# A change to a kernel

A Trainium2 kernel in raw Bass. Each change is traced through the code before it is run; then its result is given, and at the end why.

## The inputs

The reference program's inputs, by name, type and shape:

~~~text
L0_attn_x: float32 [2, 2048, 256]
L0_attn_ln_g: float32 [256]
L0_attn_ln_b: float32 [256]
L0_attn_W_in: float32 [256, 1024]
L0_attn_conv_w: float32 [512, 1, 4]
L0_attn_conv_b: float32 [512]
L0_attn_W_b: float32 [512, 16]
L0_attn_W_c: float32 [512, 16]
L0_attn_W_delta: float32 [512, 512]
L0_attn_b_delta: float32 [512]
L0_attn_log_A: float32 [512, 16]
L0_attn_Dp: float32 [512]
L0_attn_W_out: float32 [512, 256]
L0_ffn_rW1: float32 [256, 512]
L0_ffn_rb1: float32 [512]
L0_ffn_rW2: float32 [512, 4]
L0_ffn_rb2: float32 [4]
L0_ffn_We1: float32 [4, 256, 1024]
L0_ffn_be1: float32 [4, 1024]
L0_ffn_We2: float32 [4, 1024, 256]
L0_ffn_be2: float32 [4, 256]
L1_attn_Wq: float32 [256, 256]
L1_attn_bq: float32 [256]
L1_attn_Wk: float32 [256, 256]
L1_attn_bk: float32 [256]
L1_attn_Wv: float32 [256, 256]
L1_attn_bv: float32 [256]
L1_attn_Wo: float32 [256, 256]
L1_attn_bo: float32 [256]
L1_attn_Wqs: float32 [3, 16]
L1_attn_bqs: float32 [3]
L1_attn_Wks: float32 [3, 16]
L1_attn_bks: float32 [3]
L1_attn_Wvs: float32 [3, 16]
L1_attn_bvs: float32 [3]
L1_attn_temp: float32 []
L1_ffn_W1: float32 [256, 1024]
L1_ffn_b1: float32 [1024]
L1_ffn_W2: float32 [1024, 256]
L1_ffn_b2: float32 [256]
~~~

## The kernel

This version passes the check below. Parts that the changes do not touch are left out, as marked.

~~~python
from contextlib import ExitStack
import numpy as np
import concourse.bass as bass
from concourse import mybir
F32 = mybir.dt.float32
BF16 = mybir.dt.bfloat16
I32 = mybir.dt.int32
ALU = mybir.AluOpType
ACT = mybir.ActivationFunctionType
AX = mybir.AxisListType
P = 128
B, L, D = 2, 2048, 256
TOK = B * L
CH = 512
NCH = TOK // CH
CB = L // CH
# ... lines 17 to 19 left out
DB = DI // P
NS = 16
# ... lines 22 to 25 left out
NH = 16
HD = D // NH
# ... lines 28 to 36 left out
def at_least(engine, semaphore, value):
    if not (isinstance(value, int) and value <= 0):
        engine.wait_ge(semaphore, value)
def wait_alone(engine, passed, semaphore, value):
    at_least(engine, semaphore, value)
    engine.sem_inc(passed, 1)
def layer_norm(nc, dve, steps, c, src, dst, tmp, passed):
    done = [0]
    def step(last, alone=False):
# ... lines 46 to 51 left out
    stats, mv, ve, half, seed, r, t = tmp
    n = src.shape[1]
    for i in range(n):
        last = nc.vector.bn_stats(stats[:, i, :], src[:, i, :])
    step(last, alone=True)
    for i in range(n):
        last = nc.vector.bn_aggr(mv[:, i, :], stats[:, i, :])
# ... lines 59 to 63 left out
    for _ in range(3):
# ... lines 65 to 68 left out
        last = nc.vector.tensor_scalar(dst[:, i, :], src[:, i, :], mv[:, i, 0:1], r[:, i:i + 1],
                                       ALU.subtract, ALU.mult)
    step(last)
    assert done[0] == LN_STEPS
def norm_stats(nc, dve, steps, c, src, tmp, passed):
# ... lines 74 to 76 left out
        last = nc.vector.bn_stats(stats[:, i, :], src[:, i, :])
    last.then_inc(steps, 1)
    wait_alone(dve, passed, steps, c * NORM_STEPS + 1)
    for i in range(n):
        last = nc.vector.bn_aggr(mv[:, i, :], stats[:, i, :])
    last.then_inc(steps, 1)
def norm_apply(nc, done, src, dst, tmp):
    r, shift = tmp[5], tmp[6]
    for i in range(src.shape[1]):
        last = nc.scalar.activation(dst[:, i, :], src[:, i, :], ACT.Identity, scale=r[:, i:i + 1],
                                    bias=shift[:, i:i + 1])
    last.then_inc(done, 1)
def ln_buffers(sb, name):
    return (sb(name + "_stats", [P, TT, 6])[:], sb(name + "_mv", [P, TT, 2])[:],
# ... lines 91 to 109 stand in the diff
        w_bc3 = sb("w_bc3", [P, DB, 3 * 2 * NS])
        w_out = sb("w_out", [P, DB, D])
        cols = sb("cols", [P, a["cols"].shape[1]])
# ... lines 113 to 123 left out
        bqs = sb("bqs", [CX2, NH])
# ... lines 125 to 127 left out
            return cols[:, k:k + 1]
        xn_tok = sb("xn_tok", [P, TT, D])
# ... lines 130 to 145 stand in the diff
        sel = sb("sel", [6 * NS, 2 * NS], BF16)
        state = sb("state", [P, NS, DB])
# ... lines 148 to 175 left out
        ps = ctx.enter_context(nc.psum_tensor("ps1", [P, 8, CH], F32))
# ... lines 177 to 183 left out
        s = {n: sem(n) for n in names}
        side_full = [sem(f"side_full{b}") for b in range(len(SIDE))]
# ... lines 186 to 193 left out
        use = {key: i for i, key in enumerate(order)}
# ... lines 195 to 236 left out
        def _(sp):
# ... lines 238 to 266 left out
            def store_v(c):
                tok = bass.ds(c * CH, CH)
                for pair in range(2):
                    wait_read(sp, c, ("v_tok", pair))
                    sp.sem_inc(s["passed_sp"], 1)
                sp.dma_start(scr["v"][tok, :].rearrange("(s p) n -> p s n", p=P), v_tok)\
                    .then_inc(s["v_stored"], 16)
            def store_parts(c, i, name):
                wait_alone(sp, s["passed_sp"], s["parts_steps"], c * 8 + 4 * i + 4)
                for m in range(KD):
                    rows = bass.ds((c // CB) * D + m * P, P)
                    sp.dma_start(scr[name][rows, bass.ds(c % CB, 1), :, :].rearrange("p o i t -> p (o i) t"),
                                 parts[:, :, m, :]).then_inc(s[name + "_stored"], 16)
            def store_kb(c):
                wait_alone(sp, s["passed_sp"], s["kb_steps"], c * 5 + 5)
                sp.dma_start(scr["kb"][bass.ds((c // CB) * NH, NH), bass.ds(c % CB, 1), :, :]
                             .rearrange("p o i t -> p (o i) t"), kb_parts[:]).then_inc(s["kb_stored"], 16)
            def iteration(i):
                f, m, q = i + 1, i - 1, i - 2
                for n in range(NS):
# ... lines 287 to 295 left out
                        store_x2(q)
                    if n == 4 and inside(q):
# ... lines 298 to 303 stand in the diff
                        load_w1(m, 2 + (n - 8) // 2)
                    if n == 9 and inside(q):
# ... lines 306 to 315 left out
                        load_w2(i, 0)
                    if n == 15 and inside(f):
# ... lines 318 to 323 stand in the diff
            for t, name in mamba_loads[4:]:
                sp.dma_start(t[:], a[name]).then_inc(s["w_mamba"], 16)
            for t, name in moe_loads:
                sp.dma_start(t[:], a[name]).then_inc(s["w_moe"], 16)
            for t, src in moe_rows:
                sp.dma_start(t, src.partition_broadcast(P)).then_inc(s["w_moe"], 16)
# ... lines 330 to 333 left out
            for name, n in (("x2", 1), ("v", 1), ("q", 2), ("k", 2), ("kb", 1)):
                sp.wait_ge(s[name + "_stored"], 16 * n * chunks)
# ... lines 336 to 341 stand in the diff
                at_least(pe, s["bx_ready"], DB * (c * NS + n - 1))
                mm(ps[:, 2 + n % 2, :], sel[:, n:n + 1].to_broadcast([6 * NS, P]), bc3[:], start=True, stop=True)\
# ... lines 344 to 430 left out
            def base(c):
# ... lines 432 to 440 left out
            def up(c, e, half):
                pe.wait_ge(w1_loaded[e % 2], 16 * (c * 2 + e // 2 + 1))
                for i in range(4 * half, 4 * half + 4):
                    key = ("up", e, i)
                    wait_free(pe, c, key)
                    for k in range(KD):
# ... lines 447 to 452 stand in the diff
                wait_read(pe, c, ("up", e, HB - 2))
                wait_read(pe, c, ("up", e, HB - 1))
# ... lines 455 to 459 left out
                if DOWN_AFTER[at] is not None:
# ... lines 461 to 465 left out
                for i in range(2):
                    for k in range(HB):
# ... lines 468 to 474 stand in the diff
                    last = mm(bank(key)[0:rows], w[:, k, :], rhs[:, k, :],
                              start=k == 0, stop=k == KD - 1)
# ... lines 477 to 524 left out
            def key_bias(c, i):
# ... lines 526 to 529 left out
                mm(ps[0:NH, 4, :], bqs[:], cr, start=True, stop=True).then_inc(s["kb_mm"], 1)
            def iteration(i):
                f, m, q = i + 1, i - 1, i - 2
                if isinstance(i, int) and i == 1:
# ... lines 534 to 539 stand in the diff
                    if n == 1 and inside(m):
# ... lines 541 to 590 left out
                    if n == 14 and inside(m):
                        base(m)
                    if inside(i) and n + 2 < NS:
                        broadcast(i, n + 2)
# ... lines 595 to 600 stand in the diff
        @block.scalar
        def _(act):
            fn = nc.scalar.activation
            def decays(c, n):
                for m in range(DB):
                    if n == 0 and m == 0:
                        act.wait_ge(s["delta_ready"], (c + 1) * 2)
                    at_least(act, s["h_ready"], (c * NS + n - 2) * DB + m + 1)
                    fn(decay[:, n % 2, m, :], delta[:, m, :], ACT.Exp,
                       scale=neg_a[:, n * DB + m:n * DB + m + 1]).then_inc(s["decay_ready"], 1)
            def y_begin(c):
                at_least(act, s["g_ready"], c)
                act.wait_ge(s["xb_ready"], (c + 1) * DB)
                for m in range(DB):
                    fn(y[:, m, :], xb[:, m, :], ACT.Copy, scale=col("d_skip", m)).then_inc(s["y_begun"], 1)
# ... lines 616 to 635 left out
            def silus(c):
                act.wait_ge(s["edge_added"], c + 1)
                for e in range(DB):
                    fn(xb[:, e, :], xb[:, e, :], ACT.Silu).then_inc(s["xb_ready"], 1)
# ... lines 640 to 644 left out
            def copy_delta(c, m):
# ... lines 646 to 650 left out
                src = ps[:, 5, :]
                fn(pre[:, m, :], src, ACT.Identity, bias=col("b_delta", m)).then_inc(s["pre_ready"], 1)
                fn(soft[:, m, :], src, ACT.Abs, bias=col("b_delta", m)).then_inc(s["abs_ready"], 1)
            def softplus(c):
                act.wait_ge(s["abs_ready"], (c + 1) * DB)
                for i in range(2):
                    half = slice(2 * i, 2 * i + 2)
                    fn(soft[:, half], soft[:, half], ACT.Exp, scale=-1.0).then_inc(s["soft_ready"], 1)
                for i in range(2):
                    half = slice(2 * i, 2 * i + 2)
# ... lines 661 to 791 left out
            iterations(act, iteration)
# ... lines 793 to 798 stand in the diff
            def conv(c, pair):
                for tap in range(TAPS - 1):
                    back = TAPS - 1 - tap
                    for j in range(2):
# ... lines 803 to 807 left out
                        v.scalar_tensor_tensor(xb[:, e, back:], ps[:, 4 + j, 0:CH - back], col("conv_w", tap * DB + e),
                                               xb[:, e, back:], ALU.mult, ALU.add).then_inc(s["conv_steps"], 1)
            def split_bc(c):
# ... lines 811 to 816 left out
                v.tensor_tensor(bc_rest, bc_f[:], bc3[:], ALU.subtract).then_inc(steps, 1)
# ... lines 818 to 821 left out
                v.tensor_tensor(bc3[4 * NS:, :], bc_rest[4 * NS:, :], bc_mid[4 * NS:, :],
                                ALU.subtract).then_inc(steps, 1)
            def deltas(c):
                at_least(dve, s["decay_ready"], c * NS * DB)
                for i in range(2):
                    half = slice(2 * i, 2 * i + 2)
# ... lines 828 to 833 left out
                for i in range(2):
                    half = slice(2 * i, 2 * i + 2)
# ... lines 836 to 844 left out
                v.tensor_tensor(ps[:, 0, :], du[:, m, :], ps[:, 2 + n % 2, :], ALU.mult).then_inc(s["bx_ready"], 1)
# ... lines 846 to 860 left out
                v.tensor_tensor(g[:], y[:], gate[:], ALU.mult).then_inc(s["g_ready"], 1)
# ... lines 862 to 903 left out
            def base(c):
                dve.wait_ge(s["down_read"], c * 2 * NE + 6)
                for j in (1, 0):
                    dve.wait_ge(s["base_mm"], 2 * c + 2 - j)
                    rows = x1_tok[:, 2 * j:2 * j + 2, :].rearrange("p s n -> p (s n)")
# ... lines 909 to 940 left out
            def split_bias(c):
                dve.wait_ge(s["kb_scaled"], c + 1)
                at_least(dve, s["kb_stored"], 16 * c)
                steps, at, part = s["kb_steps"], c * 5, [kb_parts[:, i, :] for i in range(3)]
# ... lines 945 to 951 left out
            def iteration(i):
                f, m, q = i + 1, i - 1, i - 2
                if isinstance(i, int) and i == 1:
                    dve.wait_ge(s["w_moe"], W_MOE)
                    v.tensor_scalar(wqs[CX_AT:, :], wqs[CX_AT:, :], -1.0, None, ALU.mult).then_inc(s["signs_set"], 1)
                    v.tensor_scalar(bqs[CX_AT:, :], bqs[CX_AT:, :], -1.0, None, ALU.mult).then_inc(s["signs_set"], 1)
                for n in range(NS):
# ... lines 959 to 989 left out
                    if n == 0 and inside(q):
                        down(q, NE - 1, 1)
# ... lines 992 to 997 stand in the diff
                        split_bias(q)
                    if n == 14 and inside(f):
# ... lines 1000 to 1005 stand in the diff
            v.memset(powers[:, 0], EPS).then_inc(s["powers_set"], 1)
# ... lines 1007 to 1012 left out
            v.tensor_scalar(neg_a[:], neg_a[:], -1.0, None, ALU.mult).then_inc(s["setup_dve"], 1)
# ... lines 1014 to 1017 left out
        def _(pool):
            def times_c(c, n):
                pool.wait_ge(c_loaded[n % C_RING], 16 * (c * (NS // C_RING) + n // C_RING + 1))
                pool.wait_ge(s["h_ready"], (c * NS + n + 1) * DB)
                pool.wait_ge(s["state_kept"], c * NS + n + 1)
                for m in range(DB):
                    last = nc.gpsimd.tensor_tensor(h[:, n % 2, m, :], h[:, n % 2, m, :],
                                                   c_sb[:, n % C_RING, :], ALU.mult)
                last.then_inc(s["hc_ready"], 1)
            def add_y(c, n):
# ... lines 1028 to 1030 left out
                else:
                    pool.wait_ge(s["y_added"], c * NS + n)
# ... lines 1033 to 1038 stand in the diff
                    pool.wait_ge(s["halo_set"], 1)
                else:
                    pool.wait_ge(s["tap_ready"], c * DB)
                for tap in range(TAPS - 1):
                    k = COL_AT["conv_w"] + tap * DB
                    nc.gpsimd.tensor_tensor(edge[:, tap, :, 0:TAPS - 1 - tap], halo[:, :, tap:],
                                            cols[:, k:k + DB].unsqueeze(2).to_broadcast([P, DB, TAPS - 1 - tap]),
                                            ALU.mult).then_inc(steps, 1)
# ... lines 1047 to 1061 left out
            def split(c, i, src, part):
                steps, at = s["parts_steps"], c * 8 + 4 * i
                if part == 0:
                    if i == 0:
                        wait_read(pool, c, ("q", 0))
                        wait_read(pool, c, ("q", 1))
                        wait_alone(pool, s["passed_pool"], s["k_stored"], 32 * c)
                    else:
                        pool.wait_ge(s["k_steps"], KD * c + KD)
                        wait_alone(pool, s["passed_pool"], s["q_stored"], 32 * c + 32)
                    nc.gpsimd.tensor_copy(parts[:, 0], src).then_inc(steps, 1)
                elif part == 1:
                    pool.wait_ge(steps, at + 1)
                    nc.gpsimd.tensor_tensor(src, src, parts[:, 0], ALU.subtract).then_inc(steps, 1)
                elif part == 2:
                    wait_alone(pool, s["passed_pool"], steps, at + 2)
                    nc.gpsimd.tensor_copy(parts[:, 1], src).then_inc(steps, 1)
                else:
                    pool.wait_ge(steps, at + 3)
                    nc.gpsimd.tensor_tensor(parts[:, 2], src, parts[:, 1], ALU.subtract).then_inc(steps, 1)
            def scale(name, c):
                stats, mv, ve, half, seed, r, shift = ln_tmp
# ... lines 1084 to 1086 left out
                nc.gpsimd.tensor_tensor(half, mv[:, :, 0], powers[:, 2], ALU.mult).then_inc(scaled, 1)
# ... lines 1088 to 1090 left out
                nc.gpsimd.tensor_tensor(shift, half, r, ALU.mult).then_inc(scaled, 1)
            def iteration(i):
                f, m, q = i + 1, i - 1, i - 2
                for n in range(NS):
# ... lines 1095 to 1103 left out
                        add_y(i, n)
                    if n == 1 and inside(f):
# ... lines 1106 to 1111 stand in the diff
                        split(q, 1, k_f[:], n - 9)
            pool.wait_ge(s["powers_set"], 3)
# ... lines 1114 to 1144 stand in the diff
    back = 1
    while S_BANK[(i - back) % PER_HEAD] != S_BANK[i]:
        back += 1
    return i - back
def turn_use(step, half):
    at = PAIR * step + half
    if step > FOLD_STEP:
        at += 1
    if step > TURN_STEP:
        at += 1
# ... lines 1155 to 1186 stand in the diff
        x3 = sb("x3", [P, TT, D])
        x3b = sb("x3b", [P, TT, D])
        x3T = sb("x3T", [P, KD, CH])
        hid = sb("hid_f", [P, HB, CH])
        ysum = sb("ysum", [P, TT, D])
# ... lines 1192 to 1246 stand in the diff
            def store_y(c):
                sp.wait_ge(s["ln4_steps"], (c + 1) * LN_STEPS)
                sp.dma_start(out[bass.ds(c * CH, CH), :].rearrange("(s p) n -> p s n", p=P), ysum[:])\
# ... lines 1250 to 1252 left out
            with sp.Fori(0, chunks // 2) as r:
                for j in range(2):
                    c = 2 * r + j
                    wait_alone(sp, s["passed_sp"], s["bias_added"], c + 1)
                    load_x2((c + 2) & (NCH - 1), j)
                    store_y(c)
            sp.wait_ge(s["y_stored"], 16 * chunks)
            for j in range(2):
                sp.wait_ge(x2_loaded[j], 16 * (chunks // 2 + 1))
            for j in range(ROT):
                sp.wait_ge(stack_loaded[j], (heads // ROT + (j < 3)) * STACK_DMAS)
            sp.wait_ge(neg_loaded[0], 16 * (heads // ROT + 1))
            sp.wait_ge(s["neg_stored"], 16 * (heads + 1))
        @block.tensor
        def _(pe):
            mm = nc.tensor.matmul
            def slot(n):
                return M_AT + PAIR * n
            def max_free(use):
                at_least(pe, s["max_read"], use - PAIR + 1)
            def max_pair(use, side, turn, j, t, half):
                if t == 0 and half == 0:
                    pe.wait_ge(stack_loaded[j], (turn + 1) * STACK_DMAS)
                max_free(use)
                for i in range(PAIR):
                    k = PAIR * half + i
                    last = mm(ps[:, slot(side) + i, :], qs[0:K_MAX, j, t * P:(t + 1) * P],
                              ks[0:K_MAX, j, k * CH:(k + 1) * CH], start=True, stop=True)
                last.then_inc(s["max_mm"], 1)
            def turn_max(use, side, u):
                pe.wait_ge(s["max_ready"], u + 1)
                max_free(use)
                nc.tensor.transpose(ps[0:KT, slot(side), 0:P], row_max[:], ident[:]).then_inc(s["max_mm"], 1)
            def scores(u, j, step, qc):
                i = step * STEP + qc
                at_least(pe, s["probs_ready"], u * PER_HEAD + earlier(i) + 1 + CREDIT)
                mm(ps[:, S_BANK[i], :], ks[0:K_ALL, j, step * P:(step + 1) * P],
                   qs[0:K_ALL, j, qc * CH:(qc + 1) * CH], start=True, stop=True).then_inc(s["scores_mm"], 1)
            def values(u, j, step):
                if step == 0:
                    pe.wait_ge(s["v_staged"], u + 1)
                    at_least(pe, s["av_copied"], u)
                pe.wait_ge(s["probs_ready"], u * PER_HEAD + (step + 1) * STEP + CREDIT)
# ... lines 1296 to 1298 left out
                last.then_inc(s["av_mm"], 1)
            def turn_values(use, side, u):
                pe.wait_ge(s["av_copied"], u + 1)
# ... lines 1302 to 1305 left out
                last.then_inc(s["max_mm"], 1)
            def next_max(u, r, j, step, half, use, side):
                if step < KT // 2:
                    max_pair(use, side, r + (j + 1) // ROT, (j + 1) % ROT, KT // 2 + step, half)
                else:
                    max_pair(use, side, r + (j + 2) // ROT, (j + 2) % ROT, step - KT // 2, half)
            def step_of(u, r, j, step, use, side):
                if step == 0:
                    pe.wait_ge(neg_loaded[j], 16 * (r + 1))
                scores(u, j, step, 0)
                next_max(u, r, j, step, 0, use, side)
                scores(u, j, step, 1)
# ... lines 1318 to 1332 stand in the diff
                for j in range(ROT):
                    u = r * ROT + j
                    base = M_BASE + u * M_PER_HEAD
                    values(u, j, 0)
                    for step in range(2, KT):
                        at = turn_use(step, 0)
                        step_of(u, r, j, step, base + at, (M_BASE + at) % 2)
                        if step == TURN_STEP:
                            turn_max(base + TURN_USE, (M_BASE + TURN_USE) % 2, u + 1)
                        values(u, j, step - 1)
                    base = M_BASE + (u + 1) * M_PER_HEAD
# ... lines 1344 to 1406 left out
        def _(act):
# ... lines 1408 to 1418 left out
            act.sem_inc(s["probs_ready"], CREDIT)
# ... lines 1420 to 1432 left out
            act.wait_ge(s["weights"], 96)
# ... lines 1434 to 1454 left out
        def _(dve):
            v = nc.vector
            def slot(n):
                return M_AT + PAIR * n
            def max_pair(use, side, u, t, half):
                if t == 0 and half == 0:
                    at_least(dve, s["max_ready"], u)
                dve.wait_ge(s["max_mm"], use + 1)
# ... lines 1463 to 1482 stand in the diff
                v.reciprocal(inv[:], o[:, :, :, HD]).then_inc(s["inv_ready"], 1)
                dve.wait_ge(s["inv_ready"], u + 1)
                b, hd = h0
                v.tensor_tensor(o_all[:, bass.ds(b * KT, KT), bass.ds(hd * HD, HD)]
                                .rearrange("p (g t) n -> p t g n", t=TT),
                                o[:, :, :, 0:HD],
                                inv[:].unsqueeze(3).to_broadcast([P, TT, QC, HD]), ALU.mult)\
                    .then_inc(s["max_read"], 1)
            def step_of(u, step, use, side):
# ... lines 1492 to 1512 stand in the diff
                for quad in range(quads):
                    for j in range(ROT):
                        hd = quad * ROT + j
                        u = b * NH + hd
                        base = M_BASE + u * M_PER_HEAD
                        for step in range(2, KT):
# ... lines 1519 to 1527 stand in the diff
                        normalise(base + FOLD_USE, (M_BASE + FOLD_USE) % 2, u, (b, hd))
            dve.wait_ge(s["max_read"], M_BASE + heads * M_PER_HEAD + FOLD_USE + 1)
            def stage_o(c, chunk):
                at_least(dve, s["o_turned"], c)
                v.tensor_copy(o_tok[:], o_all[:, bass.ds(chunk * TT, TT), :]).then_inc(s["o_staged"], 1)
# ... lines 1533 to 1542 left out
            def norm4(c):
                dve.wait_ge(s["down_mm"], c + 1)
# ... lines 1545 to 1555 left out
            with dve.Fori(0, chunks - 1) as c:
                norm3(c + 1)
                stage_o(c + 2, (c + 2) & (NCH - 1))
                norm4(c)
            norm4(chunks - 1)
# ... lines 1561 to 1579 stand in the diff
                        hd = quad * ROT + j
                        stage(b * NH + hd, b, hd, j)
            pool.wait_ge(s["weights"], 96)
            with pool.Fori(0, chunks // 2) as r:
# ... lines 1584 to 1599 left out
def lay_out(i):
    def blocks(w):
        return np.ascontiguousarray(w.reshape(-1, P, w.shape[1]).transpose(1, 0, 2))
    def column(b):
# ... lines 1604 to 1629 left out
    for j, (n, rots) in enumerate((("v", (2, 1)), ("k", (1, 2)))):
        for side, rot in enumerate(rots):
            for comp in range(C3):
                row = (comp + rot) % C3
# ... lines 1634 to 1641 left out
    for side in range(2):
        for hd in range(NH):
# ... lines 1644 to 1654 left out
SCRATCH = {"x2": ([TOK, D], F32), "v": ([TOK, D], F32), "q": ([B * D, CB, 3, CH], BF16),
           "k": ([B * D, CB, 3, CH], BF16), "kb": ([HEADS, CB, 3, CH], BF16),
           "neg": ([ROT, 2, L], BF16), "c": ([NCH * NS, CH], F32)}
def kernel(**inputs):
# ... lines 1659 to 1663 left out
    a = {n[3:]: nc.dram_tensor(n, w.shape, mybir.dt.from_np(w.dtype), kind="ExternalInput").ap()
# ... lines 1665 to 1671 stand in the diff
~~~

## The check

Each version is built for the chip and then run in the instruction-level simulator with its race detector on. The run must end, and the outputs must be finite and agree with the reference within bounds. A version can fail by a data race, a semaphore race, a deadlock, NaN or inf, wrong values, a read of memory that it has not written, or a refusal by the build. The simulator fills memory that was never written with NaN and refuses most reads of bytes that still belong to an earlier tile. The race detector takes semaphore waits and drains, with what follows from them, as order. Queue order serves between TensorE's matmuls and transposes, except in the row-tile case below; on another engine it does not order a compute instruction's write after an earlier compute instruction's read, whatever the distance. It also counts as data races, when nothing orders them, two engines on one PSUM bank and 32-partition quadrant, reads included; two matmuls from different row tiles of one tiling mode into one bank and quadrant; and two Pool instructions in which different Q7 cores both read or both write the same 16 partitions, the cores being counted from each operand's start partition. A wait on an engine's compute instruction covers its earlier compute instructions. Most reads of SBUF or PSUM bytes last written under another tensor's name are refused, padding included.

## Change 1, to the kernel above

~~~diff
--- before.py
+++ after.py
@@ -91,19 +91,106 @@
             sb(name + "_ve", [P, TT])[:], sb(name + "_half", [P, TT])[:],
             sb(name + "_seed", [P, TT], I32)[:], sb(name + "_r", [P, TT])[:],
             sb(name + "_t", [P, TT])[:])
+HEADS = B * NH
+QC = L // CH
+KT = L // P
+STEP = QC
+PER_HEAD = KT * STEP
+PAIR = 2
+S_BANKS = 3
+S_BANK = [i % S_BANKS for i in range(PER_HEAD - 4)] + [0, 1, 0, 1]
+M_AT = 3
+AV_BANK = 7
+PRE_TILES = KT + KT // 2
+TURN_STEP = KT // 2
+FOLD_STEP = 1
+M_PER_HEAD = PAIR * KT + 2
+TURN_0 = PAIR * (KT + 2)
+M_FIRST = PAIR * PRE_TILES + 1
+M_BASE = M_FIRST - 1
+CREDIT = S_BANKS + 1
+ROT = 4
+STACK = 6 * HD
+K_MAX = STACK + 3
+K_ALL = K_MAX + 2
+VW = 2 * HD
+Q_PARTS = (0, 0, 1, 0, 2, 1)
+K_PARTS = (0, 1, 0, 2, 0, 1)
+STACK_DMAS = 16 * (2 * 6 + 1)
+START = {(NCH, 8): 6, (NCH, 9): 6, (NCH, 10): 6, (NCH, 11): 4, (NCH, 12): 2, (NCH, 13): 2, (NCH, 14): 4,
+         (NCH, 15): 4, (NCH + 1, 2): 3, (NCH + 1, 3): 4, (NCH + 1, 4): 2, (NCH + 1, 9): M_FIRST - 43}
+START_BANK = 2
+class Shared:
+    def __init__(self, nc, ctx):
+        def sb(name, shape, dt=F32):
+            return ctx.enter_context(nc.sbuf_tensor(name, shape, dt))
+        def sem(name):
+            return ctx.enter_context(nc.semaphore(name))
+        self.ident = sb("ident", [P, P])
+        self.stacks = sb("stacks", [P, 2 * ROT * L], BF16)
+        self.qs = self.stacks[:, 0:ROT * L].rearrange("p (j t) -> p j t", j=ROT)
+        self.ks = self.stacks[:, ROT * L:].rearrange("p (j t) -> p j t", j=ROT)
+        self.vals = sb("vals", [P, B * KT * D])
+        self.v_all = self.vals[:].rearrange("p (t n) -> p t n", n=D)
+        self.heads_v = sb("heads_v", [P, ROT * KT * VW])
+        self.vh = self.heads_v[:].rearrange("p (j t n) -> p j t n", j=ROT, t=KT)
+        self.tile_max = sb("tile_max", [P, KT, PAIR])
+        self.row_max = sb("row_max", [P, KT])
+        self.neg = sb("neg", [KT, P])
+        self.neg_parts = sb("neg_parts", [KT, 2, P], BF16)
+        names = "v_loaded max_mm max_read max_ready neg_steps neg_stored v_staged setup".split()
+        self.sems = {n: sem(n) for n in names}
+        self.stack_loaded = [sem(f"stack_loaded{j}") for j in range(ROT)]
+        self.neg_loaded = [sem(f"neg_loaded{j}") for j in range(ROT)]
+def load_stack(sp, sh, scr, head, j):
+    rows = bass.ds(head * HD, HD)
+    for i in range(6):
+        for dst, name, part in ((sh.qs, "q", Q_PARTS[i]), (sh.ks, "k", K_PARTS[i])):
+            sp.dma_start(dst[i * HD:(i + 1) * HD, j, :].rearrange("p (j t) -> p j t", t=CH),
+                         scr[name][rows, :, part, :]).then_inc(sh.stack_loaded[j], 16)
+    sp.dma_start(sh.ks[STACK:K_MAX, j, :].rearrange("p (j t) -> p j t", t=CH),
+                 scr["kb"][bass.ds(head, 1), :, :, :].rearrange("o j p t -> p (o j) t"))\
+        .then_inc(sh.stack_loaded[j], 16)
+def load_values(sp, sh, scr, b):
+    sp.dma_start(sh.v_all[:, b * KT:(b + 1) * KT, :],
+                 scr["v"][b * L:(b + 1) * L, :].rearrange("(t p) n -> p t n", p=P)).then_inc(sh.sems["v_loaded"], 16)
+def load_neg(sp, sh, scr, passed, u, j):
+    sp.wait_ge(sh.sems["neg_steps"], 3 * u + 3)
+    sp.dma_start(scr["neg"][j].rearrange("i (q p) -> q i p", p=P), sh.neg_parts[:])\
+        .then_inc(sh.sems["neg_stored"], 16)
+    wait_alone(sp, passed, sh.sems["neg_stored"], 16 * (u + 1))
+    sp.dma_start(sh.qs[K_MAX:K_ALL, j, :], scr["neg"][j]).then_inc(sh.neg_loaded[j], 16)
+def row_maxima(nc, dve, sh, use):
+    dve.wait_ge(sh.sems["max_read"], use)
+    nc.vector.tensor_reduce(sh.row_max[:], sh.tile_max[:], AX.X, ALU.max).then_inc(sh.sems["max_ready"], 1)
+def negate(nc, dve, sh, src, use, u):
+    s = sh.sems
+    dve.wait_ge(s["max_mm"], use + 1)
+    at_least(dve, s["neg_steps"], 3 * u)
+    nc.vector.tensor_scalar(sh.neg[:], src, -1.0, None, ALU.mult).then_inc(s["max_read"], 1)
+    dve.wait_ge(s["max_read"], use + 1)
+    at_least(dve, s["neg_stored"], 16 * u)
+    nc.vector.tensor_copy(sh.neg_parts[:, 0, :], sh.neg[:]).then_inc(s["neg_steps"], 1)
+    dve.wait_ge(s["neg_steps"], 3 * u + 1)
+    nc.vector.tensor_tensor(sh.neg_parts[:, 1, :], sh.neg[:], sh.neg_parts[:, 0, :], ALU.subtract)\
+        .then_inc(s["neg_steps"], 2)
+def stage_values(nc, sh, j, b, hd):
+    nc.gpsimd.tensor_copy(sh.vh[:, j, :, 0:HD], sh.v_all[:, bass.ds(b * KT, KT), bass.ds(hd * HD, HD)])\
+        .then_inc(sh.sems["v_staged"], 1)
 SLOT_OF_DOWN = [7, 8, 9, 10, 12, 13, 16, 16]
 DOWN_BANK = [4, 5, 4, 5, 4, 4, 5, 4]
 DOWN_AFTER = [None, None, 0, 1, 2, 4, 3, 5]
 SLOT_OF_UP = [6, 7, 8, 9, 10, 11, 14, 15]
 C_RING = 2
 SIDE = [6, 7, 1]
-def mamba_moe_qkv(nc, a, scr, chunks=NCH):
+def mamba_moe_qkv(nc, a, scr, sh, chunks=NCH):
     with ExitStack() as ctx:
         def sb(name, shape, dt=F32):
             return ctx.enter_context(nc.sbuf_tensor(name, shape, dt))
         def sem(name):
             return ctx.enter_context(nc.semaphore(name))
-        ident = sb("ident", [P, P])
+        ident = sh.ident
+        blocks_of = sh.stacks[:].bitcast(F32)
         part_rows = sb("part_rows", [3 * 2 * NS, 2 * NS])
         w_in = sb("w_in", [P, KD, 2 * DI])
         w_delta = sb("w_delta", [P, DB, DI])
@@ -130,16 +217,16 @@
         xnT = sb("xnT", [P, KD, CH])
         halo = sb("halo", [P, DB, TAPS - 1])
         edge = sb("edge", [P, TAPS - 1, DB, TAPS - 1])
-        pre = sb("pre", [P, DB, CH])
-        xb = sb("xb", [P, DB, CH])
+        xb = sh.vals[:, 2 * CH * DB:3 * CH * DB].rearrange("p (b t) -> p b t", b=DB)
+        pre = sh.vals[:, 3 * CH * DB:].rearrange("p (b t) -> p b t", b=DB)
         soft = sb("soft", [P, DB, CH])
-        delta = sb("delta", [P, DB, CH])
-        du = sb("du", [P, DB, CH])
+        delta = blocks_of[:, 2 * CH * DB:3 * CH * DB].rearrange("p (b t) -> p b t", b=DB)
+        du = blocks_of[:, 3 * CH * DB:].rearrange("p (b t) -> p b t", b=DB)
         gate = sb("gate", [P, DB, CH])
         g = gate
-        y = sb("y_sum", [P, DB, CH])
-        decay = sb("decay", [P, 2, DB, CH])
-        h = sb("h", [P, 2, DB, CH])
+        y = sh.heads_v[:].rearrange("p (b t) -> p b t", b=DB)
+        decay = blocks_of[:, 0:2 * CH * DB].rearrange("p (a b t) -> p a b t", a=2, b=DB)
+        h = sh.vals[:, 0:2 * CH * DB].rearrange("p (a b t) -> p a b t", a=2, b=DB)
         c_sb = sb("c_sb", [P, C_RING, CH])
         bc_f = sb("bc_f", [6 * NS, CH])
         bc3 = sb("bc3", [6 * NS, CH], BF16)
@@ -298,6 +385,10 @@
                         store_v(q)
                     if n == 7 and inside(i + 2):
                         load_x(i + 2)
+                    if n == 5 and isinstance(i, int) and i == chunks:
+                        first_loads()
+                    if n == 5 and isinstance(i, int) and i == chunks + 1:
+                        load_neg(sp, sh, scr, s["passed_sp"], 0, 0)
                     if n == 8 and inside(q):
                         store_parts(q, 0, "q")
                     if n in (8, 10) and inside(m):
@@ -318,6 +409,15 @@
                         wait_alone(sp, s["passed_sp"], s["c_stored"], 16 * (f + 1))
                         load_c(f, 0)
                         load_c(f, 1)
+            def first_loads():
+                sp.wait_ge(sh.sems["setup"], 2)
+                for name, n in (("q", 2), ("k", 2), ("kb", 1)):
+                    sp.wait_ge(s[name + "_stored"], 16 * n * CB)
+                for u in range(3):
+                    load_stack(sp, sh, scr, u, u)
+                sp.wait_ge(s["y_added"], chunks * NS)
+                sp.wait_ge(s["v_stored"], 16 * CB)
+                load_values(sp, sh, scr, 0)
             for t, name in mamba_loads[:4]:
                 sp.dma_start(t[:], a[name]).then_inc(s["w_mamba"], 16)
             load_x(0)
@@ -336,6 +436,30 @@
         @block.tensor
         def _(pe):
             mm = nc.tensor.matmul
+            begun, quota = [0], [0]
+            def start_head(k):
+                first = sh.sems
+                if k == 0:
+                    pe.wait_ge(s["bx_ready"], chunks * NS * DB)
+                at_least(pe, first["max_read"], k)
+                if k == TURN_0:
+                    pe.wait_ge(first["max_ready"], 1)
+                    nc.tensor.transpose(ps[0:KT, START_BANK, 0:P], sh.row_max[:], ident[:]).then_inc(first["max_mm"], 1)
+                    return
+                t, half = divmod(k - (k > TURN_0), PAIR)
+                j, row = divmod(t, KT)
+                if row == 0 and half == 0:
+                    pe.wait_ge(sh.stack_loaded[j], STACK_DMAS)
+                for i in range(PAIR):
+                    at = PAIR * half + i
+                    last = mm(ps[:, START_BANK + i, :], sh.qs[0:K_MAX, j, row * P:(row + 1) * P],
+                              sh.ks[0:K_MAX, j, at * CH:(at + 1) * CH], start=True, stop=True)
+                last.then_inc(first["max_mm"], 1)
+            def spare():
+                if quota[0] > 0:
+                    start_head(begun[0])
+                    begun[0] += 1
+                    quota[0] -= 1
             def broadcast(c, n):
                 if n == 0:
                     pe.wait_ge(s["bc_steps"], c * 5 + 5)
@@ -447,6 +571,7 @@
                         last = mm(bank(key), e_w1[:, e % 2, k, i * P:(i + 1) * P], x1T[:, k, :],
                                   start=k == 0, stop=k == KD - 1)
                     full(last, key)
+                    spare()
             def down(c, e, pair):
                 at = 2 * e + pair
                 pe.wait_ge(w2_loaded[e % 2], 16 * (c * 2 + e // 2 + 1))
@@ -468,7 +593,9 @@
                         last = mm(ps[:, DOWN_BANK[at], i * D:(i + 1) * D],
                                   hid[:, k, (2 * pair + i) * P:(2 * pair + i + 1) * P],
                                   e_w2[:, e % 2, k, :], start=k == 0, stop=k == HB - 1)
-                last.then_inc(s["down_mm"], 1)
+                    if i == 1:
+                        last.then_inc(s["down_mm"], 1)
+                    spare()
             def project(c, key, w, rhs, rows=P):
                 wait_free(pe, c, key)
                 for k in range(KD):
@@ -534,6 +661,7 @@
                     pe.wait_ge(s["w_moe"], W_MOE)
                     pe.wait_ge(s["signs_set"], 2)
                 for n in range(NS):
+                    quota[0] = START.get((i, n), 0) if isinstance(i, int) else 0
                     if n == 0 and inside(q):
                         down(q, NE - 1, 0)
                         down(q, NE - 1, 1)
@@ -595,6 +723,8 @@
                     if n == 15 and inside(f):
                         broadcast(f, 0)
                         broadcast(f, 1)
+                    while quota[0] > 0:
+                        spare()
             pe.wait_ge(s["w_mamba"], W_MAMBA)
             pe.wait_ge(s["setup_dve"], 5)
             iterations(pe, iteration)
@@ -793,6 +923,26 @@
         @block.vector
         def _(dve):
             v = nc.vector
+            begun = [0]
+            def set_stacks():
+                dve.wait_ge(s["h_ready"], chunks * NS * DB)
+                v.memset(sh.qs[STACK:, :, :], 1.0).then_inc(sh.sems["setup"], 1)
+                v.memset(sh.ks[STACK:, :, :], 1.0).then_inc(sh.sems["setup"], 1)
+            def start_head(k):
+                first = sh.sems
+                if k == TURN_0:
+                    negate(nc, dve, sh, ps[0:KT, START_BANK, 0:P], k, 0)
+                    return
+                t, half = divmod(k - (k > TURN_0), PAIR)
+                row = t % KT
+                if k == PAIR * KT:
+                    dve.wait_ge(first["max_ready"], 1)
+                dve.wait_ge(first["max_mm"], k + 1)
+                v.tensor_reduce(sh.tile_max[:, row, half:half + 1],
+                                ps[:, START_BANK:START_BANK + PAIR, :].rearrange("p a n -> p (a n)"),
+                                AX.X, ALU.max).then_inc(first["max_read"], 1)
+                if k == PAIR * KT - 1:
+                    row_maxima(nc, dve, sh, PAIR * KT)
             def norm0_stats(c):
                 dve.wait_ge(s["x_loaded"], 16 * (c + 1))
                 norm_stats(nc, dve, s["ln0_steps"], c, xn_tok[:], ln_tmp, s["passed_dve"])
@@ -992,6 +1142,8 @@
                         norm2_stats(q)
                     if n == 6 and inside(m):
                         weigh(m)
+                    if n == 3 and isinstance(i, int) and i == chunks:
+                        set_stacks()
                     if n == 4 and inside(f):
                         conv(f, 0)
                     if n == 9 and inside(q):
@@ -1000,6 +1152,9 @@
                         split_bc(f)
                     if n == 15 and inside(f):
                         deltas(f)
+                    for _ in range(START.get((i, n), 0) if isinstance(i, int) else 0):
+                        start_head(begun[0])
+                        begun[0] += 1
             v.memset(halo[:], 0.0).then_inc(s["halo_set"], 1)
             v.memset(state[:], 0.0).then_inc(s["setup_dve"], 1)
             v.memset(beats[:], 0.0).then_inc(s["setup_dve"], 1)
@@ -1033,6 +1188,14 @@
                 for m in range(DB):
                     last = nc.gpsimd.tensor_tensor(y[:, m, :], y[:, m, :], h[:, n % 2, m, :], ALU.add)
                 last.then_inc(s["y_added"], 1)
+            def first_values():
+                pool.wait_ge(s["g_ready"], chunks)
+                nc.gpsimd.memset(sh.vh[:, :, :, HD:], 0.0).then_inc(sh.sems["setup"], 1)
+                pool.wait_ge(sh.sems["setup"], 3)
+                nc.gpsimd.memset(sh.vh[:, :, :, HD:HD + 1], 1.0).then_inc(sh.sems["setup"], 1)
+                pool.wait_ge(sh.sems["v_loaded"], 16)
+                for j in range(ROT):
+                    stage_values(nc, sh, j, 0, j)
             def mix_edge(c):
                 steps, at = s["edge_steps"], c * EDGE_STEPS
                 if isinstance(c, int) and c == 0:
@@ -1106,6 +1269,8 @@
                         mix_edge(f)
                     if n == 6 and inside(f):
                         add_edge(f)
+                    if n == 8 and isinstance(i, int) and i == chunks:
+                        first_values()
                     if 4 <= n < 8 and inside(q):
                         split(q, 0, q_f[:], n - 4)
                     if 9 <= n < 13 and inside(q):
@@ -1114,31 +1279,6 @@
             scale("ln0", 0)
             pool.wait_ge(s["setup_dve"], 5)
             iterations(pool, iteration)
-HEADS = B * NH
-QC = L // CH
-KT = L // P
-STEP = QC
-PER_HEAD = KT * STEP
-PAIR = 2
-S_BANKS = 3
-S_BANK = [i % S_BANKS for i in range(PER_HEAD - 4)] + [0, 1, 0, 1]
-M_AT = 3
-AV_BANK = 7
-PRE_TILES = KT + KT // 2
-TURN_STEP = KT // 2
-FOLD_STEP = 1
-M_PER_HEAD = PAIR * KT + 2
-TURN_0 = PAIR * (KT + 2)
-M_FIRST = PAIR * PRE_TILES + 1
-M_BASE = M_FIRST - 1
-CREDIT = S_BANKS + 1
-ROT = 4
-STACK = 6 * HD
-K_MAX = STACK + 3
-K_ALL = K_MAX + 2
-VW = 2 * HD
-Q_PARTS = (0, 0, 1, 0, 2, 1)
-K_PARTS = (0, 1, 0, 2, 0, 1)
 def earlier(i):
     if i < 0:
         return i
@@ -1155,32 +1295,26 @@
     return at
 FOLD_USE = PAIR * (FOLD_STEP + 1)
 TURN_USE = PAIR * (TURN_STEP + 1) + 1
-def attention_ffn(nc, a, scr, out, heads=HEADS, chunks=NCH):
+def attention_ffn(nc, a, scr, out, sh, heads=HEADS, chunks=NCH):
     batches, quads = heads // NH, NH // ROT
     with ExitStack() as ctx:
         def sb(name, shape, dt=F32):
             return ctx.enter_context(nc.sbuf_tensor(name, shape, dt))
         def sem(name):
             return ctx.enter_context(nc.semaphore(name))
-        ident = sb("ident2", [P, P])
+        ident = sh.ident
+        qs, ks, vh, v_all = sh.qs, sh.ks, sh.vh, sh.v_all
+        tile_max, row_max = sh.tile_max, sh.row_max
         wo = sb("wo", [P, KD, D])
         w1 = sb("w1", [P, KD, HB * P])
         w2 = sb("w2", [P, HB, D])
         b1 = sb("b1", [P, HB])
         bo = sb("bo", [P, D])
         b2 = sb("b2", [P, D])
-        v_all = sb("v_all", [P, B * KT, D])
         o_all = sb("o_all", [P, B * KT, D])
-        qs = sb("qs", [P, ROT, L], BF16)
-        ks = sb("ks", [P, ROT, L], BF16)
-        vh = sb("vh", [P, ROT, KT, VW])
         probs = sb("probs", [P, 2, QC, CH])
         av = sb("av", [P, CH])
         inv = sb("inv", [P, TT, QC])
-        tile_max = sb("tile_max", [P, KT, PAIR])
-        row_max = sb("row_max", [P, KT])
-        neg = sb("neg", [KT, P])
-        neg_parts = sb("neg_parts", [KT, 2, P], BF16)
         xr = sb("xr", [P, 2, TT, D])
         o_tok = sb("o_tok", [P, TT, D])
         oT = sb("oT", [P, KD, CH])
@@ -1192,55 +1326,29 @@
         y = sb("y", [P, 2, TT, D])
         ln_tmp = ln_buffers(sb, "lnf")
         ps = ctx.enter_context(nc.psum_tensor("ps2", [P, 8, CH], F32))
-        names = """loads v_loaded weights setup max_mm max_read max_ready neg_steps neg_stored
-            v_staged scores_mm probs_ready av_mm av_copied inv_ready
+        names = """weights scores_mm probs_ready av_mm av_copied inv_ready
             bias_added o_staged o_turned oT_ready wo_mm r_ready ln3_steps x3_turned x3T_ready
             x3b_ready up_mm hid_ready down_mm sum_ready ln4_steps y_stored
             passed_sp passed_dve passed_pool""".split()
         s = {n: sem(n) for n in names}
-        stack_loaded = [sem(f"stack_loaded{j}") for j in range(ROT)]
-        neg_loaded = [sem(f"neg_loaded{j}") for j in range(ROT)]
+        s.update(sh.sems)
+        stack_loaded, neg_loaded = sh.stack_loaded, sh.neg_loaded
         x2_loaded = [sem(f"x2_loaded{j}") for j in range(2)]
-        STACK_DMAS = 16 * (2 * 6 + 1)
         block = ctx.enter_context(nc.Block())
         @block.sync
         def _(sp):
-            def load_stack(u, j, slots):
-                if slots is not None:
-                    wait_alone(sp, s["passed_sp"], s["scores_mm"], slots)
-                head = u & (HEADS - 1)
-                rows = bass.ds(head * HD, HD)
-                for i in range(6):
-                    for dst, name, part in ((qs, "q", Q_PARTS[i]), (ks, "k", K_PARTS[i])):
-                        sp.dma_start(dst[i * HD:(i + 1) * HD, j, :].rearrange("p (j t) -> p j t", t=CH),
-                                     scr[name][rows, :, part, :]).then_inc(stack_loaded[j], 16)
-                sp.dma_start(ks[STACK:K_MAX, j, :].rearrange("p (j t) -> p j t", t=CH),
-                             scr["kb"][bass.ds(head, 1), :, :, :].rearrange("o j p t -> p (o j) t"))\
-                    .then_inc(stack_loaded[j], 16)
-            def load_neg(u, j):
-                sp.wait_ge(s["neg_steps"], 3 * u + 3)
-                sp.dma_start(scr["neg"][j].rearrange("i (q p) -> q i p", p=P), neg_parts[:])\
-                    .then_inc(s["neg_stored"], 16)
-                wait_alone(sp, s["passed_sp"], s["neg_stored"], 16 * (u + 1))
-                sp.dma_start(qs[K_MAX:K_ALL, j, :], scr["neg"][j]).then_inc(neg_loaded[j], 16)
-            sp.wait_ge(s["setup"], 4)
-            sp.dma_start(ident[:], a["ident"]).then_inc(s["loads"], 16)
-            for u in range(3):
-                load_stack(u, u, None)
-            for b in range(B):
-                sp.dma_start(v_all[:, b * KT:(b + 1) * KT, :],
-                             scr["v"][b * L:(b + 1) * L, :].rearrange("(t p) n -> p t n", p=P))\
-                    .then_inc(s["v_loaded"], 16)
+            for b in range(1, B):
+                load_values(sp, sh, scr, b)
             for t, name in ((wo, "wo"), (w1, "w1"), (w2, "w2"), (b1, "b1")):
                 sp.dma_start(t[:], a[name]).then_inc(s["weights"], 16)
             for t, name in ((bo, "bo"), (b2, "b2")):
                 sp.dma_start(t[:], a[name].partition_broadcast(P)).then_inc(s["weights"], 16)
-            load_neg(0, 0)
             with sp.Fori(0, heads // ROT) as r:
                 for j in range(ROT):
                     u = r * ROT + j
-                    load_neg(u + 1, (j + 1) % ROT)
-                    load_stack(u + 3, (j + 3) % ROT, u * PER_HEAD + 1)
+                    load_neg(sp, sh, scr, s["passed_sp"], u + 1, (j + 1) % ROT)
+                    wait_alone(sp, s["passed_sp"], s["scores_mm"], u * PER_HEAD + 1)
+                    load_stack(sp, sh, scr, (u + 3) & (HEADS - 1), (j + 3) % ROT)
             def load_x2(c, j):
                 sp.dma_start(xr[:, j], scr["x2"][bass.ds(c * CH, CH), :].rearrange("(s p) n -> p s n", p=P))\
                     .then_inc(x2_loaded[j], 16)
@@ -1318,15 +1426,7 @@
                 scores(u, j, step, 2)
                 next_max(u, r, j, step, 1, use + 1, 1 - side)
                 scores(u, j, step, 3)
-            pe.wait_ge(s["loads"], 16)
-            n = 0
-            for t in range(PRE_TILES):
-                for half in range(PAIR):
-                    max_pair(n, n % 2, 0, t // KT, t % KT, half)
-                    n += 1
-                if n == TURN_0:
-                    turn_max(n, n % 2, 0)
-                    n += 1
+            n = M_FIRST
             step_of(0, 0, 0, 0, n, n % 2)
             step_of(0, 0, 0, 1, n + 2, n % 2)
             def four_heads(r):
@@ -1463,20 +1563,6 @@
                 v.tensor_reduce(tile_max[:, t, half:half + 1],
                                 ps[:, slot(side):slot(side) + PAIR, :].rearrange("p a n -> p (a n)"),
                                 AX.X, ALU.max).then_inc(s["max_read"], 1)
-            def row_maxima(use, u):
-                dve.wait_ge(s["max_read"], use)
-                v.tensor_reduce(row_max[:], tile_max[:], AX.X, ALU.max).then_inc(s["max_ready"], 1)
-            def negate(use, side, u):
-                dve.wait_ge(s["max_mm"], use + 1)
-                at_least(dve, s["neg_steps"], 3 * u)
-                v.tensor_scalar(neg[:], ps[0:KT, slot(side), 0:P], -1.0, None, ALU.mult)\
-                    .then_inc(s["max_read"], 1)
-                dve.wait_ge(s["max_read"], use + 1)
-                at_least(dve, s["neg_stored"], 16 * u)
-                v.tensor_copy(neg_parts[:, 0, :], neg[:]).then_inc(s["neg_steps"], 1)
-                dve.wait_ge(s["neg_steps"], 3 * u + 1)
-                v.tensor_tensor(neg_parts[:, 1, :], neg[:], neg_parts[:, 0, :], ALU.subtract)\
-                    .then_inc(s["neg_steps"], 2)
             def normalise(use, side, u, h0):
                 dve.wait_ge(s["max_mm"], use + 1)
                 o = ps[:, slot(side), :].rearrange("p (t g n) -> p t g n", g=QC, n=VW)
@@ -1492,21 +1578,7 @@
                 ahead, t = (u + 1, KT // 2 + step) if step < KT // 2 else (u + 2, step - KT // 2)
                 for half in range(PAIR):
                     max_pair(use + half, (side + half) % 2, ahead, t, half)
-            v.memset(qs[STACK:, :, :], 1.0).then_inc(s["setup"], 1)
-            v.memset(ks[STACK:, :, :], 1.0).then_inc(s["setup"], 1)
-            v.memset(vh[:, :, :, HD:], 0.0).then_inc(s["setup"], 1)
-            dve.wait_ge(s["setup"], 3)
-            v.memset(vh[:, :, :, HD:HD + 1], 1.0).then_inc(s["setup"], 1)
-            n = 0
-            for t in range(PRE_TILES):
-                for half in range(PAIR):
-                    max_pair(n, n % 2, t // KT, t % KT, half)
-                    n += 1
-                if t == KT - 1:
-                    row_maxima(n, 0)
-                if n == TURN_0:
-                    negate(n, n % 2, 0)
-                    n += 1
+            n = M_FIRST
             step_of(0, 0, n, n % 2)
             step_of(0, 1, n + 2, n % 2)
             with dve.Fori(0, batches) as b:
@@ -1519,9 +1591,9 @@
                             at = turn_use(step, 0)
                             step_of(u, step, base + at, (M_BASE + at) % 2)
                             if step == TURN_STEP - 1:
-                                row_maxima(base + turn_use(step, 1) + 1, u + 1)
+                                row_maxima(nc, dve, sh, base + turn_use(step, 1) + 1)
                             if step == TURN_STEP:
-                                negate(base + TURN_USE, (M_BASE + TURN_USE) % 2, u + 1)
+                                negate(nc, dve, sh, ps[0:KT, slot((M_BASE + TURN_USE) % 2), 0:P], base + TURN_USE, u + 1)
                         base = M_BASE + (u + 1) * M_PER_HEAD
                         step_of(u + 1, 0, base, M_BASE % 2)
                         step_of(u + 1, 1, base + 2, M_BASE % 2)
@@ -1561,19 +1633,12 @@
         @block.gpsimd
         def _(pool):
             def stage(u, b, hd, j):
-                free = (u - ROT + 1) * KT
-                wait_alone(pool, s["passed_pool"], s["av_mm"], free)
-                column = bass.ds(hd * HD, HD)
-                nc.gpsimd.tensor_copy(vh[:, j, :, 0:HD],
-                                      v_all[:, bass.ds(b * KT, KT), bass.ds(hd * HD, HD)])\
-                    .then_inc(s["v_staged"], 1)
-            pool.wait_ge(s["setup"], 4)
-            pool.wait_ge(s["v_loaded"], 32)
-            for j in range(ROT):
-                stage(j, 0, j, j)
+                wait_alone(pool, s["passed_pool"], s["av_mm"], (u - ROT + 1) * KT)
+                stage_values(nc, sh, j, b, hd)
             with pool.Fori(1, quads) as quad:
                 for j in range(ROT):
                     stage(quad * ROT + j, 0, quad * ROT + j, j)
+            pool.wait_ge(s["v_loaded"], 32)
             with pool.Fori(1, batches) as b:
                 with pool.Fori(0, quads) as quad:
                     for j in range(ROT):
@@ -1665,7 +1730,9 @@
          for n, w in arrays.items()}
     out = nc.dram_tensor("out_y", [TOK, D], F32, kind="ExternalOutput").ap()
     scr = {n: nc.dram_tensor("scratch_" + n, shape, dt).ap() for n, (shape, dt) in SCRATCH.items()}
-    mamba_moe_qkv(nc, a, scr)
-    attention_ffn(nc, a, scr, out)
+    with ExitStack() as ctx:
+        sh = Shared(nc, ctx)
+        mamba_moe_qkv(nc, a, scr, sh)
+        attention_ffn(nc, a, scr, out, sh)
     r = run_bass_kernel_spmd(nc, [arrays], core_ids=[0])
     return r.results[0]["out_y"].reshape(B, L, D)
~~~

### Trace

1. Hunks in order.
   - The constants move up. `START` and `START_BANK` are new. `Shared` allocates `stacks`, `vals`, `heads_v`, the maxima buffers and their semaphores, and helpers replace nested functions.
   - The Mamba buffers `xb`, `pre`, `delta`, `du`, `y`, `decay` and `h` become views of the shared tensors.
   - SP gains `first_loads` at (chunks, 5) and `load_neg` at (chunks+1, 5).
   - PE gains `start_head` and `spare` on PSUM banks 2 and 3.
   - DVE gains `set_stacks` at (chunks, 3) and `start_head`.
   - Pool gains `first_values` at (chunks, 8).
   - The attention kernel loses its setup, first loads, first 49 uses and first staging.

2. Do the views fit? `CH * DB` is 512 * 4 = 2048, since `y` must fill `heads_v`: 4 * 16 * 32 = 2048.
   - `stacks` is 2 * 4 * 2048 = 16384 bf16, or 8192 fp32. `decay` takes 0:4096 (the `qs` half), `delta` 4096:6144, and `du` 6144:8192 (together the `ks` half).
   - `vals` is 2 * 16 * 256 = 8192. `h` takes 0:4096 (batch 0 of `v_all`), `xb` and `pre` the rest (batch 1).
   - Space: 72 KiB of old buffers become 72 KiB of shared ones. The small maxima buffers add about 1.2 KiB, so growth is small. Each byte keeps one tensor name throughout.

3. Is `stacks` free when `set_stacks` writes it? It waits `h_ready` for `chunks * NS * DB` = 8 * 16 * 4 = 512, the last scan. That scan consumes `decay`, whose ACT producer read `delta` first. `du` is read by the DVE product that feeds the scan, and a completed later DVE instruction covers earlier ones. At i = 8, f = 9 and `inside(f)` is false, so `deltas` does not write again. That overlay is ordered.

4. Is `vals` 0:4096 free for `load_values(…, 0)`? SP waits `y_added` for 128. Pool's last `add_y` follows `times_c`, which waits `s["state_kept"]` and `s["h_ready"]`. All Pool and DVE reads of `h` precede. Batch 1 is loaded only in the second kernel, after the first block.

5. Are the scratch rows complete for heads 0 to 2? `first_loads` waits `q_stored` and `k_stored` for 32 * 4 = 128, `kb_stored` and `v_stored` for 64. By (8, 5) SP has issued chunks up to 5 or so, so could later DMAs make up the count? For q and k no: `split` waits `k_stored, 32 * c` and `q_stored, 32 * c + 32` before rewriting `parts`, and each store follows its split. `split_bias` waits `kb_stored` for 16 * c. The writer of `v_tok` is left out; its analogous wait cannot be read.

6. Counts of uses: `M_FIRST` is 2 * 24 + 1 = 49. `START` sums 6+6+6+4+2+2+4+4 = 34, then 3+4+2 = 43, then 49 - 43 = 6, giving 49. `TURN_0` = 36 is the third use in (9, 2); `row_maxima` runs after k = 31. Negation then gives `neg_steps` 3, which `load_neg` awaits at (9, 5). The attention kernel starts at n = 49, and `max_free(49)` asks `max_read` for 48; it holds 49.

7. Banks 2 and 3: k = 0 waits `bx_ready` for 512, so the DVE reads of broadcasts are over. Each later use waits `max_read` for k on PE and `max_mm` for k + 1 on DVE. One pair alternates strictly, and the printed down banks (4, 5) and side banks (6, 7, 1) are others. The transpose at k = 36 waits `max_read` 36 and `max_ready` 1. k = 32 waits `max_ready` on DVE before rewriting `tile_max`.

8. Operands: the score matmul reads 99 partitions. Rows 0:96 come from DMA, `qs` 96:99 from the memset, `ks` 96:99 from `kb`. `load_neg` writes partitions 99:101, which these matmuls do not read. The memsets start at partition 96. Pool's memsets are SBUF only.

9. Can the interleaving deadlock? In slot (8, 8), PE's second `spare` waits `max_read` 1, which DVE gives only at the end of its own slot 8. If DVE's slot 8 needs a matmul that PE issues after that `spare`, both stop. The slot bodies of both engines (541 to 590 and 959 to 989) are left out, so this stays possible but unproved. SP's `first_loads` depends on DVE slot 3 and earlier Pool work, and Pool's wait for `v_loaded` 16 depends on SP slot 5; no cycle is printed there.

10. Who increments `setup`? The old code had four increments, all on DVE. Now `set_stacks` gives two, and Pool gives two: `memset(sh.vh[:, :, :, HD:], 0.0).then_inc(sh.sems["setup"], 1)`, then one after `wait_ge(…, 3)`. SP waits `sp.wait_ge(sh.sems["setup"], 2)`. Could Pool's first increment supply the second count? The schedule would be: DVE finishes the `qs` memset (1), Pool finishes the `vh` zeros (2), SP passes while `ks[STACK:]` is still being written.

11. What orders Pool after DVE's second memset? `first_values` waits only `g_ready` for 8. If the last `g` is issued after `set_stacks`, that wait would cover both memsets. The call of `g` is left out, but PE's printed `n == 1 and inside(m)` block and `up(m)` from slot 6 suggest that `g` of chunk m is made at the start of the slot loop, before n = 3. Then `g_ready` says nothing of the memsets.

12. Do Pool's preceding instructions order it? In slots 4 to 7 it runs `split(q, 0, …)` for chunk 6: it waits reads of q and `k_stored, 32 * 6`, which SP issued in an earlier iteration. The reader of the q bank is not printed. The `scale` calls follow DVE statistics whose slots, but for `norm2_stats` in slot 0, are not printed either. SP's slot 8 `store_parts` follows Pool's split, but Pool does not wait for SP's slot 5. So no printed line orders Pool's increment after either DVE's second one or SP's wait.

13. Is the window real? Each memset covers 8192 bf16 elements per partition. The Trainium skill's Vector engine page says a memset takes one cycle per element, about 8.5 µs at 0.96 GHz, so slot 3 keeps DVE occupied for some 17 µs. Pool is free for its splits in that time if they do not depend on DVE. Pool's own wait for 3 needs all three, so that one is sound.

14. `first_values` memory: `heads_v` is `y`, last read by DVE for `g`, covered by `g_ready` 8. The ones follow the zeros by `setup` 3, and `stage_values` writes columns 0:HD, disjoint. Staging of later heads keeps `wait_alone` on `av_mm`, and `v_loaded` 32 precedes batch 1.

15. Weighing: buffer aliasing, counts and banks hold. Two exposures remain: the deadlock of step 9, resting on unseen slots, and the shared `setup` counter. For the latter the printed code gives two engines' increments that can both meet SP's wait for 2, with no printed order between them. The likely forecast is a semaphore race on `setup`. A considerable chance of passing remains if an unprinted wait orders Pool behind `set_stacks`.

Verdict before the run: it fails with a semaphore race (chance of passing: 46 in 100).

### Result

The version failed with a semaphore race.

~~~text
SemaphoreRace: SP (I-660) waits for semaphore $107 setup >= 2, which can be met by DVE (I-9993) (incremented it to 1), DVE (I-9994) (incremented it to 2) and also by DVE (I-9993) (incremented it to 1), Pool (I-11951) (incremented it to 3): on hardware the wait may pass after either.
~~~

## Trying a fix

Steps 10 to 12 found this fault: DVE I-9993 and I-9994 are the `set_stacks` memsets, Pool I-11951 the zeros memset of `first_values`, SP I-660 the `setup` wait for 2. Pool's increment must follow both DVE increments, so Pool needs a wait for 2 before it.

~~~diff
--- before.py
+++ after.py
@@ -1191,4 +1191,5 @@
             def first_values():
                 pool.wait_ge(s["g_ready"], chunks)
+                pool.wait_ge(sh.sems["setup"], 2)
                 nc.gpsimd.memset(sh.vh[:, :, :, HD:], 0.0).then_inc(sh.sems["setup"], 1)
                 pool.wait_ge(sh.sems["setup"], 3)
~~~

Pool's two increments now follow both increments that SP counts, so only the DVE memsets can meet SP's wait, and Pool's own wait for 3 is unaffected. No count or buffer changes. Pool at slot 8 now waits for DVE's slot 3, which nothing printed ties back to that Pool work, so a new deadlock is unlikely. The main risk is a second fault hidden behind this one, such as the interleaving of step 9. Chance of passing: 82 in 100.

The patched version passed the check.

The run confirms that one wait cures the fault, and the interleaving feared from step 9 did not stop the run; the patched version was not run on a chip. It keeps Pool's zeros memset from running beside the two DVE memsets, an order that the data does not need. The statement that Pool's increment must follow both DVE increments was too strict: an order after SP's wait, or a separate semaphore for Pool's two increments, would also remove the race. Pool's ones memset already waited for both. The change stands otherwise, and the printed code shows no other place to mend.

## Why change 1 failed

The check's message reports that two different sets of increments can meet SP's wait for 2. An increment that the wait did not count is safe when it is ordered after the wait, or after the increments that the wait counted. Before the change all four increments of `setup` stood in DVE's queue and SP waited for the full count of 4, so no other set could meet it.

On a chip, if Pool came second, SP could start `load_stack` into `ks` rows 96 to 98 while the `ks` memset still writes 1.0 there, and key-bias rows could be lost. Whether chip timing allows this was not run, and unprinted waits may hold Pool back.

The trace in hindsight. The forecast was right, and steps 10 to 12 decided it. Recounted: `chunks * NS * DB` is 512; `START` gives 34, 43 and 49; each memset covers 4 * 2048 = 8192 elements per partition.

Step 11 guessed where `g` is made and step 12 rested on unprinted waits; the message confirms that Pool's increment was ordered neither after DVE's second one nor after SP's wait. Steps 5 and 9 left `v_tok` and a deadlock open; the patched version keeps those lines and passes, so in the simulator neither stops it.

To carry over. When increments of one counting semaphore come from more than one queue, list them all. For each wait, check that every increment it does not count is ordered after the wait or after the increments that it counts.
